# A change to a kernel

A Trainium2 kernel in Tile. Each change is traced through the code before it is run; then its result is given, and at the end why.

## The inputs

The reference program's inputs, by name, type and shape:

~~~text
L0_attn_a_x: float32 [4, 512, 256]
L0_attn_a_qkv_w: float32 [16, 48]
L0_attn_a_conv_w0: float32 [8, 1, 3, 3]
L0_attn_a_conv_b0: float32 [8]
L0_attn_a_conv_w1: float32 [8, 1, 3, 3]
L0_attn_a_conv_b1: float32 [8]
L0_attn_a_proj_w: float32 [16, 16]
L0_attn_a_proj_b: float32 [16]
L0_attn_a_ln_w: float32 [16]
L0_attn_a_ln_b: float32 [16]
L0_attn_b_w_qkv: float32 [768, 256]
L0_attn_b_b_qkv: float32 [768]
L0_ffn_gate_W_packed: int32 [2048, 128]
L0_ffn_gate_scales: float32 [2048, 8]
L0_ffn_up_W_packed: int32 [2048, 128]
L0_ffn_up_scales: float32 [2048, 8]
L0_ffn_down_W_packed: int32 [256, 1024]
L0_ffn_down_scales: float32 [256, 64]
~~~

## The kernel

This version passes the check below. Parts that the changes do not touch are left out, as marked.

~~~python
from contextlib import ExitStack
import numpy as np
import concourse.bass as bass
import concourse.tile as tile
from concourse import mybir
from concourse.masks import make_identity
from concourse._compat import with_exitstack
F32 = mybir.dt.float32
F16 = mybir.dt.float16
I32 = mybir.dt.int32
AF = mybir.ActivationFunctionType
ALU = mybir.AluOpType
AX = mybir.AxisListType
P = 128
B, H, W = 4, 512, 256
C = 16
HEADS, HD = 16, 16
MLP = 2048
NH = MLP // P
EPS = 1e-5
MASK = -1e30
def bcast(ap, axis, n):
    shape = list(ap.shape)
    shape.insert(axis, n)
    return ap.unsqueeze(axis).broadcast_to(shape)
# ... lines 26 to 51 left out
):
    nc = tc.nc
    PE_ONLY = {mybir.EngineType.PE}
    const = ctx.enter_context(tc.tile_pool(name="const", bufs=1, side="left"))
    wpool = ctx.enter_context(tc.tile_pool(name="wffn", bufs=1, side="left"))
    dram = ctx.enter_context(tc.tile_pool(name="dram", bufs=2, space=bass.MemoryType.DRAM))
    side = ctx.enter_context(tc.tile_pool(name="ps2", bufs=2, space=bass.MemoryType.PSUM))
    single = ctx.enter_context(tc.tile_pool(name="ps1", bufs=1, space=bass.MemoryType.PSUM))
    fbank = ctx.enter_context(tc.tile_pool(name="ps3", bufs=3, space=bass.MemoryType.PSUM))
    def pair(name):
        return side.tile([P, 2, 512], F32, tag="pair", name=name)
    def one(name):
        return single.tile([P, 512], F32, tag="one", name=name)
    ident = const.tile([P, P], F32, name="ident")
    make_identity(nc, ident)
    mhalf = const.tile([P, 8], F32, name="mhalf")
    nc.vector.memset(mhalf, -0.5)
    X = [const.tile([P, 4, W], F32, name=f"X{b}") for b in range(B)]
    Wf = {
        name: [[wpool.tile([P, 512], F32, name=f"{name}{par}_{q}") for q in range(4)] for par in range(2)]
        for name in ("g", "u", "d")
    }
    def inv_root(dst, var, scale=1.0):
        n = dst.shape[-1]
        nc.gpsimd.tensor_scalar(dst, var, scale, EPS, ALU.mult, ALU.add)
        nc.gpsimd.tensor_tensor(dst, dst, mhalf[:, 0:n], ALU.pow)
    def newton_root(y, var, t, scale):
        nc.vector.tensor_scalar(var, var, scale, EPS, ALU.mult, ALU.add)
        nc.vector.tensor_scalar(t.bitcast(I32), var.bitcast(I32), 1, None, ALU.logical_shift_right)
        nc.vector.tensor_scalar(y.bitcast(I32), t.bitcast(I32), -1.0, float(0x5F3759DF), ALU.mult, ALU.add)
        for _ in range(3):
            nc.vector.tensor_tensor(t, y, y, ALU.mult)
            nc.vector.scalar_tensor_tensor(t, t, -0.5, var, ALU.mult, ALU.mult)
            nc.vector.scalar_tensor_tensor(y, t, 1.5, y, ALU.add, ALU.mult)
    def window_consts(aw):
        c = {}
        wrep = aw.tile([P, 48], F32, name="wrep")
        nc.scalar.dma_start(out=wrep, in_=qkv_w.unsqueeze(0).broadcast_to([8, C, 48]))
        prep = aw.tile([P, C], F32, name="prep")
        nc.scalar.dma_start(out=prep, in_=proj_w.unsqueeze(0).broadcast_to([8, C, C]))
        sh = aw.tile([P, 3, 8], F32, name="sh")
        nc.scalar.dma_start(out=sh, in_=shift)
        cw = aw.tile([P, 2, 3, 3, 8], F32, name="cw")
        for k, src in enumerate((conv_w0, conv_w1)):
            nc.scalar.dma_start(
                out=cw[:, k].rearrange("p a b c -> p (a b c)"), in_=src.broadcast_to([P, 72])
            )
        lnw = aw.tile([P, C], F32, name="lnw")
        nc.gpsimd.dma_start(out=lnw, in_=ln_w.broadcast_to([P, C]))
        lnb = aw.tile([P, 4], F32, name="lnb")
        for c4 in range(4):
            nc.gpsimd.dma_start(
                out=lnb[32 * c4 : 32 * c4 + 32, :],
                in_=ln_b.rearrange("o (i c) -> o i c", c=4)[:, :, c4].broadcast_to([32, 4]),
            )
        cbcol = aw.tile([C, 1], F32, name="cbcol")
# ... lines 108 to 111 left out
        pbrow = aw.tile([1, C], F32, name="pbrow")
        nc.gpsimd.dma_start(out=pbrow, in_=proj_b)
        ones = aw.tile([C, P], F32, name="ones")
        nc.vector.memset(ones, 1.0)
        halves = aw.tile([P, 64, 2], F32, name="halves")
        iv = ident.rearrange("p (n t) -> p n t", t=2)
        nc.vector.tensor_tensor(halves[:, :, 0], iv[:, :, 0], iv[:, :, 1], ALU.add)
        nc.vector.tensor_scalar(halves[:, :, 0], halves[:, :, 0], 0.5, None, ALU.mult)
        nc.vector.tensor_copy(halves[:, :, 1], halves[:, :, 0])
        c.update(lnw=lnw, lnb=lnb, halves=halves.rearrange("p n t -> p (n t)"))
        yield c
        bw = aw.tile([P, 7, 8, 8], F32, name="bw")
        nc.vector.tensor_tensor(
            bw[:, 0:6],
            bcast(bcast(sh[:, 1, :], 1, 6), 3, 8),
            bcast(wrep.rearrange("p (g d) -> p g d", d=8), 2, 8),
            ALU.mult,
        )
        wc = aw.tile([P, 2, 3, 8], F32, name="wc")
        nc.vector.tensor_tensor(wc[:, 0], cw[:, 0, 1, :, :], bcast(wrep[:, 32:40], 1, 3), ALU.mult)
        nc.vector.tensor_tensor(wc[:, 1], cw[:, 1, :, 1, :], bcast(wrep[:, 40:48], 1, 3), ALU.mult)
        def spread(dst, mask, w8):
            nc.vector.tensor_tensor(dst, bcast(mask, 2, 8), bcast(w8, 1, 8), ALU.mult)
        spread(bw[:, 6], sh[:, 1, :], wc[:, 0, 1, :])
        for t in (0, 2):
            near = aw.tile([P, 8, 8], F32, name=f"near{t}")
            spread(near, sh[:, t, :], wc[:, 0, t, :])
            nc.vector.tensor_tensor(bw[:, 6], bw[:, 6], near, ALU.add)
        taps = aw.tile([P, 3, 8, 8], F32, name="taps")
        for t in range(3):
            spread(taps[:, t], sh[:, 1, :], wc[:, 1, 2 - t, :])
        c.update(bw=bw.rearrange("p g j d -> p (g j d)"), taps=taps.rearrange("p t j d -> p (t j d)"))
        yield c
        pm = aw.tile([P, 1], F32, name="pm")
        nc.vector.tensor_reduce(pm, prep, AX.X, ALU.add)
        nc.vector.tensor_scalar(pm, pm, 1.0 / C, None, ALU.mult)
        nc.vector.tensor_scalar(prep, prep, pm, None, ALU.subtract)
        pw = aw.tile([P, 8, C], F32, name="pw")
        nc.vector.tensor_tensor(pw, bcast(sh[:, 1, :], 2, C), bcast(prep, 1, 8), ALU.mult)
        bm = aw.tile([1, 1], F32, name="bm")
        nc.vector.tensor_reduce(bm, pbrow, AX.X, ALU.add)
        nc.vector.tensor_scalar(bm, bm, 1.0 / C, None, ALU.mult)
        nc.vector.tensor_scalar(pbrow, pbrow, bm, None, ALU.subtract)
        cbm = aw.tile([C, P], F32, name="cbm")
        nc.vector.tensor_scalar(cbm, ones, cbcol, None, ALU.mult)
        ps = one("pbp")
        nc.tensor.matmul(ps[:, 0:C], cbm, prep[0:C, :], start=True, stop=False)
        nc.tensor.matmul(ps[:, 0:C], ones[0:1, :], pbrow, start=False, stop=True)
        pb = aw.tile([P, C], F32, name="pb")
        nc.vector.tensor_copy(pb, ps[:, 0:C])
        c.update(pb=pb, pw=pw.rearrange("p j c -> p (j c)"))
        yield c
    def window_load(a2, b):
        xa = a2.tile([P, 8, P], F32, tag="xa", name=f"xa{b}")
        for s in range(8):
            eng = nc.sync if s % 2 == 0 else nc.scalar
            eng.dma_start(
                out=xa[:, s, :],
                in_=x[b].rearrange("(i s r) (h w) -> s i (r h) w", s=8, r=4, h=2)[s],
            )
        nc.sync.dma_start(out=X[b], in_=x[b].rearrange("(i p) w -> p i w", p=P))
        return xa
    def window_front(a1, a2, c, b, y, state):
        mv = a1.tile([P, 8, 2], F32, tag="mv", name=f"mva{b}")
        for s in range(8):
            st = a2.tile([P, 6], F32, tag="st", name=f"sta{b}_{s}")
            nc.vector.bn_stats(st, y[:, s, :])
            nc.vector.bn_aggr(mv[:, s, :], st)
        yield 3.5
        ps = one(f"pm{b}")
        mm = ps[:, 0:16].rearrange("p (s t) -> p s t", t=2)
        nc.tensor.matmul(ps[:, 0:16], c["halves"], mv.rearrange("p s t -> p (s t)"), start=True, stop=True)
        mean = a1.tile([P, 8], F32, tag="mean", name=f"mean{b}")
        nc.vector.tensor_scalar(mean, mm[:, :, 0], -1.0, None, ALU.mult)
        off = a1.tile([P, 8], F32, tag="off", name=f"off{b}")
        nc.vector.tensor_tensor(off, mv[:, :, 0], mean, ALU.add)
        nc.vector.tensor_tensor(off, off, off, ALU.mult)
        nc.vector.tensor_tensor(off, off, mm[:, :, 1], ALU.add)
        rs = a1.tile([P, 8], F32, tag="rs", name=f"rsa{b}")
        inv_root(rs, off)
        nc.gpsimd.tensor_tensor(mean, mean, rs, ALU.mult)
        for s in range(8):
            nc.scalar.activation(
                y[:, s, :], y[:, s, :], AF.Identity, bias=mean[:, s : s + 1], scale=rs[:, s : s + 1]
            )
        yield 5.5
        ps = pair(f"yTp{b}")
        for s in range(8):
            nc.tensor.transpose(ps[:, s // 4, (s % 4) * P : (s % 4 + 1) * P], y[:, s, :], ident)
        yT = a1.tile([P, 8, P], F32, tag="yT", name=f"yT{b}")
        nc.scalar.copy(yT.rearrange("p s q -> p (s q)"), ps.rearrange("p a q -> p (a q)"))
        yield 1.5
        T = a2.tile([P, 8, 8, 8, 8], F32, tag="T", name=f"T{b}")
        lp = one(f"lepe{b}")
        for u in range(4):
            ps = pair(f"qkv{b}_{u}")
            for a in range(2):
                s = 2 * u + a
                nc.tensor.matmul(ps[:, a, 0:448], yT[:, s, :], c["bw"], start=True, stop=True)
                t0, t1 = (1 if s == 0 else 0), (2 if s == 7 else 3)
                nc.tensor.matmul(
                    lp[:, (s - 1 + t0) * 64 : (s - 1 + t1) * 64],
                    yT[:, s, :],
                    c["taps"][:, t0 * 64 : t1 * 64],
                    start=s == 0,
                    stop=s == 7,
                    skip_group_check=True,
                )
            nc.scalar.copy(
                T[:, 0:7, 2 * u : 2 * u + 2].rearrange("p g a j d -> p g a (j d)"),
                ps[:, :, 0:448].rearrange("p a (g e) -> p g a e", g=7),
            )
            yield 0.5
        nc.scalar.copy(T[:, 7].rearrange("p s j d -> p (s j d)"), lp)
        state[b] = (y, T)
    def window_middle(a1, a2, c, b, state, fill=iter(())):
        y, T = state[b]
        att = a1.tile([P, 8, 8, C], F32, tag="att", name=f"att{b}")
        state[b] = (y, att)
        scale = 8.0 ** -0.5
        for br in (1, 0):
            def win(g):
                return T[:, g] if br == 0 else T[:, g].rearrange("p s j d -> p j s d")
            qv, kv, vv, lv = win(br), win(2 + br), win(4 + br), win(6 + br)
            av = (att if br == 0 else att.rearrange("p s j c -> p j s c"))[:, :, :, 8 * br : 8 * br + 8]
            sc = a1.tile([P, 64, 8], F32, tag="sc", name=f"sc{b}_{br}")
            for hf in range(2):
                tmp = a2.tile([P, 4, 8, 8, 8], F32, tag="tmp", name=f"tq{b}_{br}_{hf}")
                for k4 in range(4):
                    nc.vector.tensor_tensor(tmp[:, k4], qv, bcast(kv[:, :, 4 * hf + k4, :], 2, 8), ALU.mult)
                nc.vector.tensor_reduce(
                    sc[:, :, 4 * hf : 4 * hf + 4].rearrange("p w k -> p k w"),
                    tmp.rearrange("p k w q d -> p k (w q) d"),
                    AX.X,
                    ALU.add,
                )
                yield 4.9
            mx = a1.tile([P, 64], F32, tag="mx", name=f"mx{b}_{br}")
            nc.vector.tensor_reduce(mx, sc, AX.X, ALU.max)
            nc.vector.tensor_tensor(sc, sc, bcast(mx, 2, 8), ALU.subtract)
            nc.scalar.activation(sc, sc, AF.Exp, scale=scale)
            next(fill, None)
            sm = a1.tile([P, 64], F32, tag="sm", name=f"sm{b}_{br}")
            nc.vector.tensor_reduce(sm, sc, AX.X, ALU.add)
            nc.vector.reciprocal(sm, sm)
            nc.vector.tensor_tensor(sc, sc, bcast(sm, 2, 8), ALU.mult)
            yield 4.5
            scq = sc.rearrange("p (w q) k -> p w q k", w=8)
            for hf in range(2):
                ws = slice(4 * hf, 4 * hf + 4)
                tmp = a2.tile([P, 8, 4, 8, 8], F32, tag="tmp", name=f"tv{b}_{br}_{hf}")
                for k in range(8):
                    nc.vector.tensor_tensor(
                        tmp[:, k], bcast(scq[:, ws, :, k], 3, 8), bcast(vv[:, ws, k, :], 2, 8), ALU.mult
                    )
                nc.vector.tensor_tensor(tmp[:, 0:4], tmp[:, 0:4], tmp[:, 4:8], ALU.add)
                nc.vector.tensor_tensor(tmp[:, 0:2], tmp[:, 0:2], tmp[:, 2:4], ALU.add)
                nc.vector.tensor_tensor(tmp[:, 0], tmp[:, 0], tmp[:, 1], ALU.add)
                nc.vector.tensor_tensor(av[:, ws], tmp[:, 0], lv[:, ws], ALU.add)
                yield 5.3
    def window_back(a1, a2, c, b, state, hf):
        y, att = state[b]
        s4 = slice(4 * hf, 4 * hf + 4)
        attf = att.rearrange("p s j c -> p s (j c)")
        n = f"{b}_{hf}"
        if hf == 0:
            state[b, "zx"] = a1.tile([P, 4, W], F32, tag="zx", name=f"zx{b}")
        zx = state[b, "zx"]
        pss = pair(f"aTp{n}")
        ps = pss[:, 0, :]
        for s in range(4):
            nc.tensor.transpose(ps[:, s * P : (s + 1) * P], attf[:, 4 * hf + s], ident)
        aT = a1.tile([P, 4, P], F32, tag="aT", name=f"aT{n}")
        nc.scalar.copy(aT.rearrange("p s q -> p (s q)"), ps)
        yield 1.0
        ps = pss[:, 1, :]
        for s in range(4):
            nc.tensor.matmul(ps[:, s * P : (s + 1) * P], aT[:, s, :], c["pw"], start=True, stop=True)
        pr = a1.tile([P, 32, C], F32, tag="pr", name=f"pr{n}")
        nc.vector.tensor_tensor(pr, ps.rearrange("p (n c) -> p n c", c=C), bcast(c["pb"], 1, 32), ALU.add)
        sq = a2.tile([P, 32, C], F32, tag="sq", name=f"sqa{n}")
        nc.scalar.activation(sq, pr, AF.Square)
        ss = a2.tile([P, 32], F32, tag="ss", name=f"ss{n}")
        nc.vector.tensor_reduce(ss, sq, AX.X, ALU.add)
        root = a2.tile([P, 2, 32], F32, tag="root", name=f"root{n}")
        newton_root(root[:, 0], ss, root[:, 1], 1.0 / C)
        nc.vector.tensor_tensor(pr, pr, bcast(root[:, 0], 2, C), ALU.mult)
        nc.vector.tensor_tensor(pr, pr, bcast(c["lnw"], 1, 32), ALU.mult)
        z = a2.tile([P, 8, 4, C], F32, tag="sq", name=f"z{n}")
        nc.vector.tensor_tensor(
            z.rearrange("p j s c -> p s j c"),
            pr.rearrange("p (s j) c -> p s j c", s=4),
            y[:, s4].rearrange("p s (j c) -> p s j c", c=C),
            ALU.add,
        )
        yield 7.5
        ps = pair(f"zT{n}")
        for j in range(8):
            nc.tensor.transpose(
                ps[0:64, j // 4, (j % 4) * P : (j % 4 + 1) * P], z[:, j].rearrange("p s c -> p (s c)"), ident
            )
        zs = a2.tile([64, P, 8], F32, tag="zs", name=f"zs{n}")
        for k, copy in ((0, nc.scalar.copy), (1, nc.vector.tensor_copy)):
            copy(
                zs[:, :, 4 * k : 4 * k + 4].rearrange("q p j -> q j p"),
                ps[0:64, k, :].rearrange("q (j p) -> q j p", p=P),
            )
        for s in range(4):
            for cg in range(4):
                q = s * C + 4 * cg
                (nc.sync if cg % 2 == 0 else nc.scalar).dma_start(
                    out=zx[hf::2, cg, 64 * s : 64 * s + 64],
                    in_=zs[q : q + 4].rearrange("q (i e) j -> q i (e j)", i=16),
                )
        if hf == 1:
            yield 4.5
            for i in range(4):
                nc.vector.scalar_tensor_tensor(
                    X[b][:, i, :], zx[:, i, :], c["lnb"][:, i : i + 1], X[b][:, i, :], ALU.add, ALU.add
                )
            yield 0.0
        else:
            yield 1.5
    def dequant(take, temp):
        mats = {"g": (gate_p, gate_s), "u": (up_p, up_s), "d": (down_p, down_s)}
        for at, n in enumerate(("g0", "u0", "g1", "u1", "d0", "d1", "g2", "u2", "g3", "u3", "d2", "d3")):
            name, q = n[0], int(n[1])
            src, scl = mats[name]
            cols = slice(q * 512, (q + 1) * 512)
            pk = take(I32, f"pk{n}", at < 6, 0)
            nc.sync.dma_start(out=pk, in_=src[:, cols])
            sb = take(F32, f"sb{n}", at < 6, 1)
            for k in range(8):
                eng = nc.sync if k % 2 == 0 else nc.scalar
                eng.dma_start(out=sb[16 * k : 16 * k + 16, :], in_=scl[k : k + 1, cols].broadcast_to([16, 512]))
            w = temp.tile([P, 512], I32, tag="dw", name=f"dw{n}")
            nc.vector.tensor_scalar(w, pk, 12, 0x000F0000, ALU.logical_shift_left, ALU.bitwise_and)
            nc.vector.scalar_tensor_tensor(w, pk, 15, w, ALU.bitwise_and, ALU.bitwise_or)
            v = pk
            nc.vector.scalar_tensor_tensor(v, w, 3, w, ALU.logical_shift_left, ALU.bitwise_or)
            nc.vector.tensor_scalar(
                v, v, 9, 0x8E008E00 - (1 << 32), ALU.logical_shift_left, ALU.bitwise_and
            )
            halves16 = v.bitcast(F16).rearrange("p (n t) -> p n t", t=2)
            for par in range(2):
                nc.vector.scalar_tensor_tensor(
                    Wf[name][par][q], halves16[:, :, par], 16384.0, sb, ALU.mult, ALU.mult
                )
            yield 2.9
    def norm_rows(pool, b, name, out, first=4.5):
        xb = X[b]
        mv = pool.tile([P, 4, 2], F32, tag="mv", name=f"mv_{name}")
        for i in range(4):
            st = pool.tile([P, 6], F32, tag="st", name=f"st_{name}_{i}")
            nc.vector.bn_stats(st, xb[:, i, :])
            nc.vector.bn_aggr(mv[:, i, :], st)
        rs = pool.tile([P, 4], F32, tag="rs", name=f"rs_{name}")
        inv_root(rs, mv[:, :, 1])
        xT = pool.tile([P, 2, 512], F32, tag="xT", name=f"xT_{name}", bufs=3)
        ps = pair(f"xTp_{name}")
        for i in range(4):
            xn = pool.tile([P, 2, P], F32, tag="xn", name=f"xn_{name}_{i}")
            nc.vector.tensor_scalar(
                xn,
                xb[:, i, :].rearrange("p (j par) -> p par j", par=2),
                mv[:, i, 0:1],
                rs[:, i : i + 1],
                ALU.subtract,
                ALU.mult,
            )
            yield first if i == 0 else 0.6
            for par in range(2):
                nc.tensor.transpose(ps[:, par, i * P : (i + 1) * P], xn[:, par, :], ident)
        nc.scalar.copy(xT, ps)
        out.append(xT)
        yield 1.3
    def ffn(pool, ipool, b, xT, name, tanh, last):
        for half in range(2):
            inter = []
            for n in range(8 * half, 8 * half + 8):
                q, o = n // 4, (n % 4) * P
                pg = fbank.tile([P, 512], F32, tag="ps", name=f"pg_{name}_{n}")
                for par in range(2):
                    nc.tensor.matmul(
                        pg, Wf["g"][par][q][:, o : o + P], xT[:, par, :], start=par == 0, stop=par == 1
                    )
                gs = pool.tile([P, 512], F32, tag="gs", name=f"gs_{name}_{n}")
                if tanh:
                    nc.scalar.copy(gs, pg)
                    g2 = pool.tile([P, 512], F32, tag="g2", name=f"g2_{name}_{n}")
                    nc.scalar.activation(g2, gs, AF.Square, scale=0.044715 ** 0.5)
                    nc.vector.scalar_tensor_tensor(g2, g2, 1.0, gs, ALU.add, ALU.mult)
                    nc.scalar.activation(g2, g2, AF.Tanh, scale=0.7978845608028654)
                else:
                    nc.scalar.activation(gs, pg, AF.Gelu_apprx_tanh)
                yield
                pu = fbank.tile([P, 512], F32, tag="ps", name=f"pu_{name}_{n}")
                for par in range(2):
                    nc.tensor.matmul(
                        pu, Wf["u"][par][q][:, o : o + P], xT[:, par, :], start=par == 0, stop=par == 1
                    )
                it = ipool.tile([P, 512], F32, tag="it", name=f"it_{name}_{n}")
                if tanh:
                    gu = pool.tile([P, 512], F32, tag="gu", name=f"gu_{name}_{n}")
                    nc.vector.scalar_tensor_tensor(gu, pu, 0.5, gs, ALU.mult, ALU.mult)
                    nc.vector.scalar_tensor_tensor(it, g2, 1.0, gu, ALU.add, ALU.mult)
                else:
                    nc.vector.tensor_tensor(it, pu, gs, ALU.mult)
                inter.append(it)
                yield
            for i in range(4):
                po = fbank.tile([P, 512], F32, tag="ps", name=f"po_{name}_{half}_{i}")
                for k in range(8):
                    n = 8 * half + k
                    j, par = n // 2, n % 2
                    nc.tensor.matmul(
                        po[:, 0:W],
                        inter[k][:, i * P : (i + 1) * P],
                        Wf["d"][par][j // 2][:, (j % 2) * W : (j % 2 + 1) * W],
                        start=k == 0,
                        stop=k == 7,
                    )
                    if k % 4 == 3:
                        yield
                nc.vector.tensor_tensor(X[b][:, i, :], po[:, 0:W], X[b][:, i, :], ALU.add)
                if last and half == 1:
                    nc.sync.dma_start(out=out[b, i * P : (i + 1) * P, :], in_=X[b][:, i, :])
    def causal_consts(bc, c):
        wqk_t = bc.tile([P, 2, 2, HEADS, HD], F32, name="wqk_t")
        wv_t = bc.tile([P, 2, 256], F32, name="wv_t")
        nc.sync.dma_start(out=wv_t, in_=wv)
        bv_t = bc.tile([P, 256], F32, name="bv_t")
        nc.scalar.dma_start(out=bv_t, in_=bv.broadcast_to([P, 256]))
        bias_t = bc.tile([P, 512], F32, name="bias_t")
        rt = bc.tile([P, 4, 4, 32], F32, name="rt")
        mask = bc.tile([P, 512], F32, name="mask")
# ... lines 448 to 452 left out
        sq = bc.tile([P, 4, HEADS, 32], F32, name="sq")
        nc.vector.memset(sq, 0.0)
        sk = [bc.tile([P, HEADS, 32], F32, name=f"sk{i}") for i in range(2)]
# ... lines 456 to 458 left out
        V = bc.tile([P, 4, HEADS, 32], F32, name="V")
        nc.vector.memset(V, 0.0)
        nc.vector.memset(V[:, :, :, HD : HD + 1], 1.0)
        with tc.tile_pool(name="prep", bufs=1, side="left") as prep_pool:
            rows = prep_pool.tile([32, 4, 512], F32, name="rope_rows")
            nc.sync.dma_start(out=rows, in_=rope[0:32])
            brow = prep_pool.tile([1, 2, HEADS, HD], F32, name="brow")
# ... lines 466 to 472 left out
            for kind in range(2):
                w = prep_pool.tile([P, 2, HEADS, 32], F32, name=f"wraw{kind}")
# ... lines 475 to 478 left out
            one_row = prep_pool.tile([1, P], F32, name="one_row")
# ... lines 480 to 496 left out
        c.update(wqk=wqk_t, wv=wv_t, bv=bv_t, bias=bias_t, rt=rt, mask=mask, sq=sq, sk=sk, V=V)
    def causal_attention(b1, b2, b4, c, b, xT):
        sq, sk, v, rt = c["sq"], c["sk"], c["V"], c["rt"]
        qT = b1.tile([P, 4, 512], F32, tag="qT", name=f"qT{b}")
        kT = b1.tile([P, 4, 512], F32, tag="kT", name=f"kT{b}")
        def project(i):
            ps = pair(f"qkv_b{b}_{i}")
            rows = slice(i * P, (i + 1) * P)
            for par in range(2):
                nc.tensor.matmul(
                    ps[:, 0, :], xT[:, par, rows], c["wqk"][:, :, par], start=par == 0, stop=par == 1
                )
            for par in range(2):
                nc.tensor.matmul(
                    ps[:, 1, 0:256], xT[:, par, rows], c["wv"][:, par, :], start=par == 0, stop=par == 1
                )
            qb = b2.tile([P, 2, HEADS, HD], F32, tag="qb", name=f"qb{b}_{i}")
            nc.vector.tensor_tensor(qb.rearrange("p k h d -> p (k h d)"), ps[:, 0, :], c["bias"], ALU.add)
            nc.vector.tensor_tensor(
                v[:, i, :, 0:HD],
                ps[:, 1, 0:256].rearrange("p (h d) -> p h d", d=HD),
                c["bv"].rearrange("p (h d) -> p h d", d=HD),
                ALU.add,
            )
            for kind, dst in ((0, sq[:, i]), (1, sk[i % 2])):
                cos, sin = rt[:, 2 * kind, i, 0:HD], rt[:, 2 * kind + 1, i, 0:HD]
                turned = b4.tile([P, HEADS, 2, 8], F32, tag="turned", name=f"turned{b}_{i}_{kind}")
                for half in range(2):
                    nc.gpsimd.tensor_tensor(
                        turned[:, :, half],
                        qb[:, kind, :, 8 - 8 * half : 16 - 8 * half],
                        bcast(sin[:, 8 * half : 8 * half + 8], 1, HEADS),
                        ALU.mult,
                    )
                straight = b2.tile([P, HEADS, HD], F32, tag="straight", name=f"straight{b}_{i}_{kind}")
                nc.vector.tensor_tensor(straight, qb[:, kind], bcast(cos, 1, HEADS), ALU.mult)
                nc.vector.tensor_tensor(
                    dst[:, :, 0:HD], straight, turned.rearrange("p h a d -> p h (a d)"), ALU.add
                )
        def turn(i):
            rows = slice(i * P, (i + 1) * P)
            ps = pair(f"qkT{b}_{i}")
            for kind, src in ((0, sq[:, i]), (1, sk[i % 2])):
                flat = src.rearrange("p h d -> p (h d)")
                for g in range(4):
                    nc.tensor.transpose(ps[:, kind, g * P : (g + 1) * P], flat[:, g * P : (g + 1) * P], ident)
            nc.scalar.copy(qT[:, :, rows], ps[:, 0, :].rearrange("p (g q) -> p g q", g=4))
            nc.scalar.copy(kT[:, :, rows], ps[:, 1, :].rearrange("p (g q) -> p g q", g=4))
# ... lines 545 to 552 left out
        def maxima(g, tiles):
# ... lines 554 to 569 left out
            for hl in range(4):
                for i, at, n in places:
                    h = 4 * g + hl
                    junk = b2.tile([P, 512], F32, tag="junk", name=f"junk{b}_{i}_{h}")
# ... lines 574 to 591 left out
        def weights(g, tiles):
# ... lines 593 to 606 left out
            for k in range(2):
                e = b4.tile([P, 2, 512], F32, tag="e", name=f"e{b}_{g}_{tiles[0]}_{k}")
# ... lines 609 to 620 left out
        def values(g, tiles):
            if tiles[0] == 0:
                outs[g] = one(f"o{b}_{g}")
            for kt in tiles:
                n = 512 - kt * P
                for hl in range(4):
                    h0 = 32 * hl
                    e, at = es[g, kt, hl // 2]
                    nc.tensor.matmul(
                        outs[g][h0 : h0 + 32, kt * P : 512],
                        v[:, kt, 4 * g + hl, :],
                        e[:, hl % 2, at : at + n],
                        start=kt == 0,
                        stop=kt == 3,
                    )
            if tiles[-1] == 3:
                oT = b2.tile([P, 512], F32, tag="oT", name=f"oT{b}_{g}")
                nc.vector.tensor_copy(oT, outs[g])
                outs[g] = oT
        def finish(g):
# ... lines 641 to 644 left out
            inv = b2.tile([P, 4, 4], F32, tag="inv", name=f"inv{b}_{g}")
            nc.vector.reciprocal(inv, got[:, :, :, HD])
            o = b2.tile([P, 4, 4, HD], F32, tag="o", name=f"on{b}_{g}")
# ... lines 648 to 673 left out
    def weave(main, work, share):
        with tc.manual_schedule(engines=PE_ONLY):
            owed = 0.0
            for w in work:
                owed += w * share
                while owed >= 1.72:
                    owed -= 1.72
                    next(main, None)
            for _ in main:
                pass
    def last_on(engine):
        return next(i for i in reversed(nc.cur_bb.bb.instructions) if i.engine == engine)
    def drain(work):
        for _ in work:
            pass
    def along(work, other):
        for w in work:
            yield w + next(other, 0.0)
        for w in other:
            yield w
    def between(work, other):
        for w in work:
            yield w
            next(other, None)
        yield from other
    got, state = [], {}
    with ExitStack() as left:
        aw = left.enter_context(tc.tile_pool(name="aw", bufs=1, side="left"))
        a1 = left.enter_context(tc.tile_pool(name="a1", bufs=1, side="left"))
        a2 = left.enter_context(tc.tile_pool(name="a2", bufs=2, side="left"))
        f1 = ctx.enter_context(tc.tile_pool(name="f1", bufs=2, side="right"))
        i1 = ctx.enter_context(tc.tile_pool(name="i1", bufs=10, side="right"))
        def take(dt, name, early, k):
            pool, tag = (i1, "it") if early else (f1, ("g2", "gu")[k])
            return pool.tile([P, 512], dt, tag=tag, name=name)
        xa = window_load(a2, 0)
        made = window_consts(aw)
        words = dequant(take, a1)
        with tc.manual_schedule(engines={mybir.EngineType.PE, mybir.EngineType.DVE}):
            wconst = next(made)
            front = window_front(a1, a2, wconst, 0, xa, state)
            next(front)
            next(front)
            next(made)
            next(words)
            next(words)
            next(front)
            next(words)
            next(words)
            drain(front)
            y1 = window_load(a2, 1)
            middle = window_middle(a1, a2, wconst, 0, state, words)
            next(middle)
            next(made)
            for _ in range(8):
                next(middle)
            backs = [window_back(a1, a2, wconst, 0, state, hf) for hf in range(2)]
            next(backs[0])
            next(middle)
            next(backs[0])
            next(backs[1])
            next(backs[0])
            next(backs[1])
            front = window_front(a1, a2, wconst, 1, y1, state)
            next(backs[1])
            next(front)
            for step in backs + [middle]:
                drain(step)
            drain(norm_rows(f1, 0, "f0", got))
        for eng in (mybir.EngineType.DVE, mybir.EngineType.SP, mybir.EngineType.Activation):
            left.enter_context(tc.issue_after(last_on(eng)))
        def beside_window(b):
            middle = window_middle(a1, a2, wconst, b, state)
            if b == 1:
                yield from front
                middle = along(middle, words)
            other = iter(())
            if b + 1 < B:
                other = window_front(a1, a2, wconst, b + 1, window_load(a2, b + 1), state)
            yield from between(middle, other)
            for hf in range(2):
                yield from window_back(a1, a2, wconst, b, state, hf)
            yield from norm_rows(f1, b, f"f{b}", got)
        for b in range(3):
            weave(ffn(f1, i1, b, got[b], f"f{b}", False, False), beside_window(b + 1), 0.8 if b == 0 else 1.0)
    bc = ctx.enter_context(tc.tile_pool(name="bc", bufs=1, side="left"))
    cc, got2, mine, mem = {}, [], [], {}
    def beside_causal(b):
        if b == 0:
            yield from causal_consts(bc, cc)
            mem["b1"] = ctx.enter_context(tc.tile_pool(name="b1", bufs=1, side="left"))
            mem["b2"] = ctx.enter_context(tc.tile_pool(name="b2", bufs=2, side="left"))
            mem["b4"] = ctx.enter_context(tc.tile_pool(name="b4", bufs=4, side="left"))
            yield from norm_rows(f1, b, f"b{b}", mine)
        yield from causal_attention(mem["b1"], mem["b2"], mem["b4"], cc, b, mine[b])
        yield from norm_rows(f1, b, f"s{b}", got2)
        if b + 1 < B:
            yield from norm_rows(f1, b + 1, f"b{b + 1}", mine, 0.6)
    weave(ffn(f1, i1, 3, got[3], "f3", True, False), beside_causal(0), 0.85)
    for b in range(3):
        weave(ffn(f1, i1, b, got2[b], f"s{b}", True, True), beside_causal(b + 1), 0.9)
    weave(ffn(f1, i1, 3, got2[3], "s3", False, True), iter(()), 1.0)
def _constants():
    p = np.arange(P)[:, None, None] // C
    t = np.arange(3)[None, :, None]
    j = np.arange(8)[None, None, :]
    shift = (p == j + t - 1).astype(np.float32)
    inv = (1.0 / 10000.0 ** (np.arange(0, HD, 2, dtype=np.float32) / np.float32(HD))).astype(np.float32)
# ... lines 782 to 785 left out
    for half, sign in ((0, -1.0), (1, 1.0)):
# ... lines 787 to 792 left out
def _lay_out(inp):
# ... lines 794 to 797 left out
    turn = np.r_[8:16, 0:8]
# ... lines 799 to 809 left out
    def hidden(a):
        return asc(a.reshape(8, P, 2, -1).transpose(3, 0, 2, 1).reshape(-1, MLP))
    conv_b = np.concatenate([np.tile(got["attn_a_conv_b0"], 8), np.tile(got["attn_a_conv_b1"], 8)])
# ... lines 813 to 833 left out
def kernel(**inputs):
# ... lines 835 to 842 left out
    for name, a in laid.items():
        arrays[f"in_{name}_dram"] = a
        args.append(nc.dram_tensor(f"in_{name}_dram", a.shape, _mybir.dt.from_np(a.dtype), kind="ExternalInput").ap())
    args.append(nc.dram_tensor("out_0_dram", (B, H, W), _mybir.dt.float32, kind="ExternalOutput").ap())
# ... lines 847 to 851 left out
~~~

## The check

Each version is built for the chip and then run in the instruction-level simulator with its race detector on. The run must end, and the outputs must be finite and agree with the reference within bounds. A version can fail by a data race, a semaphore race, a deadlock, NaN or inf, wrong values, a read of memory that it has not written, or a refusal by the build. The simulator fills memory that was never written with NaN and refuses most reads of bytes that still belong to an earlier tile. Tile gives a tile its slot at its first write; tiles of one tag take their slots in the order in which the code first writes them, while other ready work may be reordered; a deadlock over slots is found when the kernel is built.

## Change 1, to the kernel above

~~~diff
--- before.py
+++ after.py
@@ -118,7 +118,7 @@
         nc.vector.tensor_tensor(halves[:, :, 0], iv[:, :, 0], iv[:, :, 1], ALU.add)
         nc.vector.tensor_scalar(halves[:, :, 0], halves[:, :, 0], 0.5, None, ALU.mult)
         nc.vector.tensor_copy(halves[:, :, 1], halves[:, :, 0])
-        c.update(lnw=lnw, lnb=lnb, halves=halves.rearrange("p n t -> p (n t)"))
+        c.update(lnb=lnb, halves=halves.rearrange("p n t -> p (n t)"))
         yield c
         bw = aw.tile([P, 7, 8, 8], F32, name="bw")
         nc.vector.tensor_tensor(
@@ -147,7 +147,12 @@
         nc.vector.tensor_scalar(pm, pm, 1.0 / C, None, ALU.mult)
         nc.vector.tensor_scalar(prep, prep, pm, None, ALU.subtract)
         pw = aw.tile([P, 8, C], F32, name="pw")
-        nc.vector.tensor_tensor(pw, bcast(sh[:, 1, :], 2, C), bcast(prep, 1, 8), ALU.mult)
+        nc.vector.tensor_tensor(
+            pw.rearrange("p j (c i) -> p j c i", c=4),
+            bcast(bcast(sh[:, 1, :], 2, 4), 3, 4),
+            bcast(prep.rearrange("p (i c) -> p c i", c=4), 1, 8),
+            ALU.mult,
+        )
         bm = aw.tile([1, 1], F32, name="bm")
         nc.vector.tensor_reduce(bm, pbrow, AX.X, ALU.add)
         nc.vector.tensor_scalar(bm, bm, 1.0 / C, None, ALU.mult)
@@ -158,19 +163,21 @@
         nc.tensor.matmul(ps[:, 0:C], cbm, prep[0:C, :], start=True, stop=False)
         nc.tensor.matmul(ps[:, 0:C], ones[0:1, :], pbrow, start=False, stop=True)
         pb = aw.tile([P, C], F32, name="pb")
-        nc.vector.tensor_copy(pb, ps[:, 0:C])
-        c.update(pb=pb, pw=pw.rearrange("p j c -> p (j c)"))
+        nc.vector.tensor_copy(pb.rearrange("p (c i) -> p c i", c=4), ps[:, 0:C].rearrange("p (i c) -> p c i", c=4))
+        lnp = aw.tile([P, C], F32, name="lnp")
+        nc.vector.tensor_copy(lnp.rearrange("p (c i) -> p c i", c=4), lnw.rearrange("p (i c) -> p c i", c=4))
+        c.update(lnw=lnp, pb=pb, pw=pw.rearrange("p j c -> p (j c)"))
         yield c
-    def window_load(a2, b):
+    def window_load(a2, b, eng=None):
         xa = a2.tile([P, 8, P], F32, tag="xa", name=f"xa{b}")
         for s in range(8):
-            eng = nc.sync if s % 2 == 0 else nc.scalar
-            eng.dma_start(
+            (nc.sync if s % 2 == 0 else eng or nc.sync).dma_start(
                 out=xa[:, s, :],
                 in_=x[b].rearrange("(i s r) (h w) -> s i (r h) w", s=8, r=4, h=2)[s],
             )
+        return xa
+    def rows_load(b):
         nc.sync.dma_start(out=X[b], in_=x[b].rearrange("(i p) w -> p i w", p=P))
-        return xa
     def window_front(a1, a2, c, b, y, state):
         mv = a1.tile([P, 8, 2], F32, tag="mv", name=f"mva{b}")
         for s in range(8):
@@ -224,114 +231,160 @@
             yield 0.5
         nc.scalar.copy(T[:, 7].rearrange("p s j d -> p (s j d)"), lp)
         state[b] = (y, T)
-    def window_middle(a1, a2, c, b, state, fill=iter(())):
+    def window_middle(a1, a2, c, b, state):
         y, T = state[b]
         att = a1.tile([P, 8, 8, C], F32, tag="att", name=f"att{b}")
         state[b] = (y, att)
         scale = 8.0 ** -0.5
-        for br in (1, 0):
-            def win(g):
-                return T[:, g] if br == 0 else T[:, g].rearrange("p s j d -> p j s d")
-            qv, kv, vv, lv = win(br), win(2 + br), win(4 + br), win(6 + br)
-            av = (att if br == 0 else att.rearrange("p s j c -> p j s c"))[:, :, :, 8 * br : 8 * br + 8]
-            sc = a1.tile([P, 64, 8], F32, tag="sc", name=f"sc{b}_{br}")
+        def half(hf):
+            return slice(4 * hf, 4 * hf + 4)
+        def flat(t):
+            return t.rearrange("p a b c -> p (a b c)")
+        def scores(br):
+            sc = a1.tile([P, 8, 8, 8], F32, tag="sc", name=f"sc{b}_{br}")
             for hf in range(2):
-                tmp = a2.tile([P, 4, 8, 8, 8], F32, tag="tmp", name=f"tq{b}_{br}_{hf}")
-                for k4 in range(4):
-                    nc.vector.tensor_tensor(tmp[:, k4], qv, bcast(kv[:, :, 4 * hf + k4, :], 2, 8), ALU.mult)
+                tmp = a1.tile([P, 4, 8, 64], F32, tag="tmp", name=f"tq{b}_{br}_{hf}")
+                if br == 0:
+                    nc.vector.tensor_tensor(
+                        tmp.rearrange("p w k (q d) -> p (w k) q d", d=8),
+                        bcast(T[:, 0, half(hf)].rearrange("p w q d -> p w (q d)"), 2, 8).rearrange(
+                            "p w k (q d) -> p w k q d", d=8),
+                        bcast(T[:, 2, half(hf)].rearrange("p w k d -> p (w k) d"), 2, 8),
+                        ALU.mult,
+                    )
+                else:
+                    nc.vector.tensor_tensor(
+                        tmp,
+                        bcast(flat(T[:, 1]), 1, 4),
+                        bcast(T[:, 3, half(hf)].rearrange("p k j d -> p k (j d)"), 2, 8),
+                        ALU.mult,
+                    )
+                dst = sc[:, half(hf)].rearrange("p w q k -> p w k q") if br == 0 else (
+                    sc[:, :, :, half(hf)].rearrange("p s j k -> p k s j"))
                 nc.vector.tensor_reduce(
-                    sc[:, :, 4 * hf : 4 * hf + 4].rearrange("p w k -> p k w"),
-                    tmp.rearrange("p k w q d -> p k (w q) d"),
-                    AX.X,
+                    dst, tmp.rearrange("p a b (c d) -> p a b c d", d=8), AX.X, ALU.add
+                )
+                yield 4.6
+            mx = a1.tile([P, 64], F32, tag="mx", name=f"mx{b}_{br}")
+            sk = sc.rearrange("p s j k -> p (s j) k")
+            nc.vector.tensor_reduce(mx, sk, AX.X, ALU.max)
+            nc.vector.tensor_tensor(sk, sk, bcast(mx, 2, 8), ALU.subtract)
+            order = "p s j k -> p s k j" if br == 0 else "p s j k -> p k s j"
+            e = a2.tile([P, 8, 8, 8], F32, tag="ek", name=f"ek{b}_{br}")
+            nc.scalar.activation(e, sc.rearrange(order), AF.Exp, scale=scale)
+            state[b, br] = e
+            yield 1.4
+        def values(br):
+            e = state[b, br]
+            sm = a1.tile([P, 8, 8], F32, tag="sm", name=f"sm{b}_{br}")
+            order = "p s k j -> p s j k" if br == 0 else "p k s j -> p s j k"
+            nc.vector.tensor_reduce(sm, e.rearrange(order), AX.X, ALU.add)
+            smf = sm.rearrange("p s j -> p (s j)")
+            nc.vector.reciprocal(smf, smf)
+            nc.vector.tensor_tensor(e, e, bcast(sm, 2, 8) if br == 0 else bcast(sm, 1, 8), ALU.mult)
+            yield 2.3
+            for hf in range(2):
+                tmp = a1.tile([P, 4, 8, 64] if br == 0 else [P, 8, 4, 64], F32, tag="tmp", name=f"tv{b}_{br}_{hf}")
+                if br == 0:
+                    nc.vector.tensor_tensor(
+                        tmp.rearrange("p w k (q d) -> p (w k) q d", d=8),
+                        bcast(flat(e[:, half(hf)]), 2, 8).rearrange("p (n q) d -> p n q d", q=8),
+                        bcast(T[:, 4, half(hf)].rearrange("p w k d -> p (w k) d"), 2, 8),
+                        ALU.mult,
+                    )
+                    part = lambda k: tmp[:, :, k]
+                else:
+                    nc.vector.tensor_tensor(
+                        tmp.rearrange("p k s (j d) -> p k (s j) d", d=8),
+                        bcast(e[:, :, half(hf)].rearrange("p k s j -> p k (s j)"), 3, 8),
+                        bcast(T[:, 5].rearrange("p k j d -> p k (j d)"), 2, 4).rearrange(
+                            "p k s (j d) -> p k s j d", d=8),
+                        ALU.mult,
+                    )
+                    part = lambda k: tmp[:, k]
+                for n in (4, 2, 1):
+                    nc.vector.tensor_tensor(part(slice(0, n)), part(slice(0, n)), part(slice(n, 2 * n)), ALU.add)
+                nc.vector.tensor_tensor(
+                    att[:, half(hf), :, 8 * br : 8 * br + 8],
+                    part(0).rearrange("p s (j d) -> p s j d", d=8),
+                    T[:, 6 + br, half(hf)],
                     ALU.add,
                 )
-                yield 4.9
-            mx = a1.tile([P, 64], F32, tag="mx", name=f"mx{b}_{br}")
-            nc.vector.tensor_reduce(mx, sc, AX.X, ALU.max)
-            nc.vector.tensor_tensor(sc, sc, bcast(mx, 2, 8), ALU.subtract)
-            nc.scalar.activation(sc, sc, AF.Exp, scale=scale)
-            next(fill, None)
-            sm = a1.tile([P, 64], F32, tag="sm", name=f"sm{b}_{br}")
-            nc.vector.tensor_reduce(sm, sc, AX.X, ALU.add)
-            nc.vector.reciprocal(sm, sm)
-            nc.vector.tensor_tensor(sc, sc, bcast(sm, 2, 8), ALU.mult)
-            yield 4.5
-            scq = sc.rearrange("p (w q) k -> p w q k", w=8)
+                yield 5.1
+        yield from scores(0)
+        yield from scores(1)
+        yield from values(0)
+        yield from values(1)
+    def window_back(a1, a2, c, b, state):
+        y, att = state[b]
+        attf = att.rearrange("p s j c -> p s (j c)")
+        zx = a1.tile([P, 4, W], F32, tag="zx", name=f"zx{b}")
+        ss = a1.tile([P, 2, 32], F32, tag="ss", name=f"ss{b}")
+        prs = {}
+        def project(hf):
+            n = f"{b}_{hf}"
+            pss = pair(f"aTp{n}")
+            ps = pss[:, 0, :]
+            for s in range(4):
+                nc.tensor.transpose(ps[:, s * P : (s + 1) * P], attf[:, 4 * hf + s], ident)
+            aT = a1.tile([P, 4, P], F32, tag="aT", name=f"aT{n}")
+            nc.scalar.copy(aT.rearrange("p s q -> p (s q)"), ps)
+            yield 1.2
+            ps = pss[:, 1, :]
+            for s in range(4):
+                nc.tensor.matmul(ps[:, s * P : (s + 1) * P], aT[:, s, :], c["pw"], start=True, stop=True)
+            yield 0.0
+            pr = prs[hf] = a2.tile([P, 32, C], F32, tag="pr", name=f"pr{n}")
+            nc.vector.tensor_tensor(pr, ps.rearrange("p (n c) -> p n c", c=C), bcast(c["pb"], 1, 32), ALU.add)
+            sq = a2.tile([P, 32, C], F32, tag="sq", name=f"sqa{n}")
+            nc.scalar.activation(sq, pr, AF.Square)
+            nc.vector.tensor_tensor(pr, pr, bcast(c["lnw"], 1, 32), ALU.mult)
+            nc.vector.tensor_reduce(ss[:, hf], sq, AX.X, ALU.add)
+            yield 1.8
+        def turn():
+            root = a1.tile([P, 2, 64], F32, tag="root", name=f"root{b}")
+            newton_root(root[:, 0], ss.rearrange("p a n -> p (a n)"), root[:, 1], 1.0 / C)
+            zs = []
             for hf in range(2):
-                ws = slice(4 * hf, 4 * hf + 4)
-                tmp = a2.tile([P, 8, 4, 8, 8], F32, tag="tmp", name=f"tv{b}_{br}_{hf}")
-                for k in range(8):
-                    nc.vector.tensor_tensor(
-                        tmp[:, k], bcast(scq[:, ws, :, k], 3, 8), bcast(vv[:, ws, k, :], 2, 8), ALU.mult
-                    )
-                nc.vector.tensor_tensor(tmp[:, 0:4], tmp[:, 0:4], tmp[:, 4:8], ALU.add)
-                nc.vector.tensor_tensor(tmp[:, 0:2], tmp[:, 0:2], tmp[:, 2:4], ALU.add)
-                nc.vector.tensor_tensor(tmp[:, 0], tmp[:, 0], tmp[:, 1], ALU.add)
-                nc.vector.tensor_tensor(av[:, ws], tmp[:, 0], lv[:, ws], ALU.add)
-                yield 5.3
-    def window_back(a1, a2, c, b, state, hf):
-        y, att = state[b]
-        s4 = slice(4 * hf, 4 * hf + 4)
-        attf = att.rearrange("p s j c -> p s (j c)")
-        n = f"{b}_{hf}"
-        if hf == 0:
-            state[b, "zx"] = a1.tile([P, 4, W], F32, tag="zx", name=f"zx{b}")
-        zx = state[b, "zx"]
-        pss = pair(f"aTp{n}")
-        ps = pss[:, 0, :]
-        for s in range(4):
-            nc.tensor.transpose(ps[:, s * P : (s + 1) * P], attf[:, 4 * hf + s], ident)
-        aT = a1.tile([P, 4, P], F32, tag="aT", name=f"aT{n}")
-        nc.scalar.copy(aT.rearrange("p s q -> p (s q)"), ps)
-        yield 1.0
-        ps = pss[:, 1, :]
-        for s in range(4):
-            nc.tensor.matmul(ps[:, s * P : (s + 1) * P], aT[:, s, :], c["pw"], start=True, stop=True)
-        pr = a1.tile([P, 32, C], F32, tag="pr", name=f"pr{n}")
-        nc.vector.tensor_tensor(pr, ps.rearrange("p (n c) -> p n c", c=C), bcast(c["pb"], 1, 32), ALU.add)
-        sq = a2.tile([P, 32, C], F32, tag="sq", name=f"sqa{n}")
-        nc.scalar.activation(sq, pr, AF.Square)
-        ss = a2.tile([P, 32], F32, tag="ss", name=f"ss{n}")
-        nc.vector.tensor_reduce(ss, sq, AX.X, ALU.add)
-        root = a2.tile([P, 2, 32], F32, tag="root", name=f"root{n}")
-        newton_root(root[:, 0], ss, root[:, 1], 1.0 / C)
-        nc.vector.tensor_tensor(pr, pr, bcast(root[:, 0], 2, C), ALU.mult)
-        nc.vector.tensor_tensor(pr, pr, bcast(c["lnw"], 1, 32), ALU.mult)
-        z = a2.tile([P, 8, 4, C], F32, tag="sq", name=f"z{n}")
-        nc.vector.tensor_tensor(
-            z.rearrange("p j s c -> p s j c"),
-            pr.rearrange("p (s j) c -> p s j c", s=4),
-            y[:, s4].rearrange("p s (j c) -> p s j c", c=C),
-            ALU.add,
-        )
-        yield 7.5
-        ps = pair(f"zT{n}")
-        for j in range(8):
-            nc.tensor.transpose(
-                ps[0:64, j // 4, (j % 4) * P : (j % 4 + 1) * P], z[:, j].rearrange("p s c -> p (s c)"), ident
-            )
-        zs = a2.tile([64, P, 8], F32, tag="zs", name=f"zs{n}")
-        for k, copy in ((0, nc.scalar.copy), (1, nc.vector.tensor_copy)):
-            copy(
-                zs[:, :, 4 * k : 4 * k + 4].rearrange("q p j -> q j p"),
-                ps[0:64, k, :].rearrange("q (j p) -> q j p", p=P),
-            )
-        for s in range(4):
-            for cg in range(4):
-                q = s * C + 4 * cg
-                (nc.sync if cg % 2 == 0 else nc.scalar).dma_start(
-                    out=zx[hf::2, cg, 64 * s : 64 * s + 64],
-                    in_=zs[q : q + 4].rearrange("q (i e) j -> q i (e j)", i=16),
-                )
-        if hf == 1:
-            yield 4.5
+                pr = prs[hf]
+                nc.vector.tensor_tensor(pr, pr, bcast(root[:, 0, 32 * hf : 32 * hf + 32], 2, C), ALU.mult)
+                z = a2.tile([P, 8, C, 4], F32, tag="sq", name=f"z{b}_{hf}")
+                nc.vector.tensor_tensor(
+                    z.rearrange("p j (c i) s -> p s j c i", c=4),
+                    pr.rearrange("p (s j) (c i) -> p s j c i", s=4, c=4),
+                    y[:, 4 * hf : 4 * hf + 4].rearrange("p s (j i c) -> p s j c i", j=8, c=4),
+                    ALU.add,
+                )
+                zs.append(z)
+            state[b, "z"] = zs
+            yield 5.0
+        def move(hf):
+            n = f"{b}_{hf}"
+            z = state[b, "z"][hf]
+            ps = pair(f"zT{n}")
+            for j in range(8):
+                nc.tensor.transpose(
+                    ps[0:64, j // 4, (j % 4) * P : (j % 4 + 1) * P],
+                    z[:, j].rearrange("p c s -> p (c s)"),
+                    ident,
+                )
+            zs = a2.tile([64, P, 8], F32, tag="zs", name=f"zs{n}")
+            at = ps[0:64].rearrange("q a (j p) -> q (a j) p", p=P)
+            for k, copy in ((0, nc.scalar.copy), (1, nc.vector.tensor_copy)):
+                copy(zs[:, 64 * k : 64 * k + 64, :].rearrange("q p j -> q j p"), at[:, :, 64 * k : 64 * k + 64])
+            zd = dram.tile([4, 16, 16, 64], F32, tag="zd", name=f"zd{n}")
+            nc.sync.dma_start(out=zd.rearrange("c m n e -> (c m) (n e)"), in_=zs.rearrange("q p j -> q (p j)"))
+            for c4 in range(4):
+                nc.sync.dma_start(
+                    out=zx[32 * c4 + hf : 32 * c4 + 32 : 2].rearrange("n i (s e) -> n (i s) e", s=4),
+                    in_=zd[c4].rearrange("m n e -> n m e"),
+                )
+        def add():
             for i in range(4):
                 nc.vector.scalar_tensor_tensor(
                     X[b][:, i, :], zx[:, i, :], c["lnb"][:, i : i + 1], X[b][:, i, :], ALU.add, ALU.add
                 )
-            yield 0.0
-        else:
-            yield 1.5
+        return project, turn, move, add
     def dequant(take, temp):
         mats = {"g": (gate_p, gate_s), "u": (up_p, up_s), "d": (down_p, down_s)}
         for at, n in enumerate(("g0", "u0", "g1", "u1", "d0", "d1", "g2", "u2", "g3", "u3", "d2", "d3")):
@@ -341,9 +394,7 @@
             pk = take(I32, f"pk{n}", at < 6, 0)
             nc.sync.dma_start(out=pk, in_=src[:, cols])
             sb = take(F32, f"sb{n}", at < 6, 1)
-            for k in range(8):
-                eng = nc.sync if k % 2 == 0 else nc.scalar
-                eng.dma_start(out=sb[16 * k : 16 * k + 16, :], in_=scl[k : k + 1, cols].broadcast_to([16, 512]))
+            nc.sync.dma_start(out=sb, in_=scl[:, cols].unsqueeze(1).broadcast_to([8, 16, 512]))
             w = temp.tile([P, 512], I32, tag="dw", name=f"dw{n}")
             nc.vector.tensor_scalar(w, pk, 12, 0x000F0000, ALU.logical_shift_left, ALU.bitwise_and)
             nc.vector.scalar_tensor_tensor(w, pk, 15, w, ALU.bitwise_and, ALU.bitwise_or)
@@ -706,7 +757,7 @@
         def take(dt, name, early, k):
             pool, tag = (i1, "it") if early else (f1, ("g2", "gu")[k])
             return pool.tile([P, 512], dt, tag=tag, name=name)
-        xa = window_load(a2, 0)
+        xa = window_load(a2, 0, nc.scalar)
         made = window_consts(aw)
         words = dequant(take, a1)
         with tc.manual_schedule(engines={mybir.EngineType.PE, mybir.EngineType.DVE}):
@@ -719,40 +770,52 @@
             next(words)
             next(front)
             next(words)
-            next(words)
+            rows_load(0)
             drain(front)
             y1 = window_load(a2, 1)
-            middle = window_middle(a1, a2, wconst, 0, state, words)
+            rows_load(1)
+            middle = window_middle(a1, a2, wconst, 0, state)
             next(middle)
             next(made)
-            for _ in range(8):
+            for _ in range(9):
                 next(middle)
-            backs = [window_back(a1, a2, wconst, 0, state, hf) for hf in range(2)]
-            next(backs[0])
+            project, turn, move, add = window_back(a1, a2, wconst, 0, state)
+            first, second = project(0), project(1)
+            next(first)
             next(middle)
-            next(backs[0])
-            next(backs[1])
-            next(backs[0])
-            next(backs[1])
-            front = window_front(a1, a2, wconst, 1, y1, state)
-            next(backs[1])
-            next(front)
-            for step in backs + [middle]:
-                drain(step)
+            next(first)
+            next(second)
+            next(first)
+            next(second)
+            next(second)
+            drain(turn())
+            move(0)
+            move(1)
+            next(words)
+            add()
             drain(norm_rows(f1, 0, "f0", got))
+            drain(middle)
         for eng in (mybir.EngineType.DVE, mybir.EngineType.SP, mybir.EngineType.Activation):
             left.enter_context(tc.issue_after(last_on(eng)))
         def beside_window(b):
             middle = window_middle(a1, a2, wconst, b, state)
             if b == 1:
-                yield from front
+                yield from window_front(a1, a2, wconst, 1, y1, state)
                 middle = along(middle, words)
             other = iter(())
             if b + 1 < B:
                 other = window_front(a1, a2, wconst, b + 1, window_load(a2, b + 1), state)
+                rows_load(b + 1)
             yield from between(middle, other)
+            project, turn, move, add = window_back(a1, a2, wconst, b, state)
             for hf in range(2):
-                yield from window_back(a1, a2, wconst, b, state, hf)
+                yield from project(hf)
+            yield from turn()
+            for hf in range(2):
+                move(hf)
+                yield 1.5
+            yield 6.0
+            add()
             yield from norm_rows(f1, b, f"f{b}", got)
         for b in range(3):
             weave(ffn(f1, i1, b, got[b], f"f{b}", False, False), beside_window(b + 1), 0.8 if b == 0 else 1.0)
~~~

### Trace

1. Hunks in order.
 - `window_consts`: `lnw` leaves the first `c.update`. `pw`, `pb` and a new `lnp` take channel order (c i) instead of (i c).
 - `window_load`: takes `eng`. The load of `X[b]` moves to `rows_load`.
 - `window_middle`: no `fill`; now `scores(0)`, `scores(1)`, `values(0)`, `values(1)`. `tmp` moves to `a1` (one slot); new tag `ek` in `a2`.
 - `window_back`: returns `project, turn, move, add`. `pr` goes to `a2`; `ss` and `root` go to `a1`. `zx` is filled through a DRAM tile `zd`.
 - `dequant`: one DMA fills `sb`.
 - Prologue: `range(8)` becomes `range(9)`, the calls to `next(words)` move, and `drain(middle)` stands last.
 - `beside_window`: drives the new functions.

2. Channel order. `pw[p, j, 4c+i]` takes `prep[p, 4i+c]`; both inputs have shape [128, 8, 4, 4]. `pb` and `lnp` are permuted by the same pair of patterns. The matmul for `pb` still uses the unpermuted `prep`, and only the copy out of PSUM permutes. `c["lnw"]` is set before the third `yield c`, and the third `next(made)` comes before any `project`. Consistent.

3. Are the scores right? For br 0, `tmp[w,k,q,d]` = q[w,q,d]·k[w,k,d], reduced over d into `sc` viewed as w k q. For br 1, `tmp[k,s,j,d]` uses `T[:, 1]` at (s,j) and `T[:, 3]` at (k,j), reduced into `sc` viewed as k s j. `e` is [s,k,j] for br 0 and [k,s,j] for br 1; `sm` is broadcast at axis 2 and axis 1 respectively. These agree. Some operands of one instruction are written with different shapes but equal element counts, such as [128,4,512] beside [128,4,8,64]. The Trainium skill does not say how a builder treats that, so nothing rests on it.

4. Values. br 0 multiplies `e[w,k,q]` by `T[:, 4]`[w,k,d], and the adds of 4, 2 and 1 fold axis k. br 1 multiplies `e[k,s,j]` by `T[:, 5]`[k,j,d] and folds the leading axis. The last add writes `att[:, half(hf), :, 8 * br : 8 * br + 8]`. So a row group s of `att` is complete only after both `values(0)` and `values(1)` have passed its half.

5. Count the yields of the new `window_middle`. `scores` yields 4.6 twice and 1.4 once, three in all. `values` yields 2.3 once and 5.1 twice (that `yield` is inside `for hf`), also three. The total is 12:
 - 1–3 `scores(0)`, 4–6 `scores(1)`;
 - 7 softmax of br 0, 8 `values(0)` hf 0, 9 `values(0)` hf 1;
 - 10 softmax of br 1, 11 `values(1)` hf 0, 12 `values(1)` hf 1.

6. Run the prologue against that list. `next(middle)` is number 1. `for _ in range(9): next(middle)` makes numbers 2 to 10. After number 10, `att[:, :, :, 0:8]` is written for all eight s, and `att[:, :, :, 8:16]` is written nowhere. The next call is `next(first)`, which runs `project(0)` to its first yield: `nc.tensor.transpose(ps[:, s * P : (s + 1) * P], attf[:, 4 * hf + s], ident)` for s = 0..3. `attf[:, 0]` is 128 columns, j·16 + ch, of which ch 8..15 belong to br 1.

7. Question: does some earlier instruction write those bytes? The only writer of channels 8..15 is the last add in `values(1)`; number 11 comes with the `next(middle)` after `next(first)`. `att` for b = 0 is the first tile of its tag in `a1`, so no earlier batch left values there. The transposes therefore read eight of every sixteen columns unwritten.

8. Could scheduling put the write first? The region is under `tc.manual_schedule(engines={mybir.EngineType.PE, mybir.EngineType.DVE})`, and dependencies follow traced accesses. A read traced before the write makes the write wait for the read, never the reverse. No schedule repairs it.

9. The second half. `next(second)` runs the transposes of `attf[:, 4..7]` after number 11, which wrote only s 0..3 of br 1. Number 12 runs only at `drain(middle)`, after `turn()`, `move`, `add()` and `norm_rows`. Those transposes read unwritten channels as well. As a cross-check on the old count: the old middle had 10 yields and 1 + 8 = 9 preceded `backs[0]`, leaving only the last half, so its first half was complete. The new 12 with 10 before leaves two steps undone, which confirms the count.

10. Where the bytes go: the transpose output is copied to `aT`, multiplied by `pw`, squared, and ends in `X[0]` through `zx`. NaN fill would spread through the matmul over all channels of the affected rows, but the offending access itself is the transpose.

11. Remaining places. In `move`, q = 16c + 4i + s, so `zd[c, m, n, e]` has m = 4i + s. `zx[32 * c4 + hf : 32 * c4 + 32 : 2]` is 16 partitions, with free index (i s) e. That matches the old destination 32·c + 2n + hf, column group i, offset 64s. The write and read of `zd` go through a tracked DRAM tile, so the read waits on the write's completion; the Trainium skill says the queue alone would not order them.

12. `y` as `p s (j i c) -> p s j c i` matches `pr` in (c i) order and `z` as `p s j c i`. Tag `sq` is first written in the order sqa0, sqa1, z0, z1 on two slots. Both sums into `ss` precede z0. Closed.

13. `sb` gets 8 × 16 × 512 from `scl`, with row k repeated on 16 partitions, the same content as the eight old DMAs.

14. Words: four steps run in the prologue (g0, u0, g1, u1), and d0, d1 run in the first steps of `along`. With share 0.8, the first `po` matmul needs 17 resumes of `main`, about 36 units of work. The front of batch 1 (about 12.5) plus two middle steps of about 7.5 gives about 27.5, so d0 and d1 are traced before their use.

15. `beside_window` exhausts `middle` through `between` before `project`, so batches 1 to 3 lack the fault of steps 6 and 9. Space: `tmp` loses 8 KiB, `ek` adds 4 KiB and `pr` adds 2 KiB; a net fall.

16. Weighing: one fault was found, certain on every schedule. In batch 0 the PE transposes of `att` read channels 8..15 before any instruction has written them, through `range(9)` against a generator of twelve steps. The forecast is a read of never-written memory at the first `project(0)` transpose; if the simulator let that read through, NaN would be the later sign.

Verdict before the run: it reads memory that it has not written, or goes out of bounds (chance of passing: 3 in 100).

### Result

The version produced NaN or inf.

~~~text
NonfiniteError: aTp0_0_369 has 32768 nan elements, 50%
~~~

## Trying a fix

Steps 6 to 9 found it. `aTp0_0_369` is the tile of the first `project(0)` transposes; 32768 = 64 partitions × 512 columns, the channels 8..15 of step 6, half of one bank. A tenth loop pass runs number 11 first; the `next(middle)` already there then supplies number 12.

~~~diff
--- before.py
+++ after.py
@@ -778,5 +778,5 @@
             next(middle)
             next(made)
-            for _ in range(9):
+            for _ in range(10):
                 next(middle)
             project, turn, move, add = window_back(a1, a2, wconst, 0, state)
~~~

Eleven steps now precede `next(first)`, so all channels of s 0..3 are written; the twelfth precedes `next(second)`, so s 4..7 are too. `drain(middle)` only ends the generator. No tile is added and the tile order within each tag stays the same. The remaining risk is a fault that the NaN hid, in the `zd` reads and writes or in d0 and d1, now traced among the `it` tiles; recounting both found none. Chance of passing: 86 in 100.

The patched version passed the check.

The run confirms that eleven steps before `next(first)` and twelve before `next(second)` are enough, and the check found no further fault in the patched version; that version was not run on a chip. The patch cures the fault and, apart from this count, keeps every hunk of the change. Step 12 now stands where step 11 stood, after the first transposes. No run tested the `zd` or `sb` hunks alone.

## Why change 1 failed

A read traced before its producer gets no dependency on it, so nothing makes it wait for the data. Before the change, nine of the ten steps of `middle` came before `backs[0]`, and the last step wrote only the second half of `att`, which `project`'s predecessor read later.

A chip would be harmed too: it would transpose leftover bytes, giving wrong values, though no chip was run.

The trace in hindsight. The forecast was right about the cause. Steps 5, 6 and 7 decided it, and they hold.

The message reports NaN in the transposes' PSUM result, not a refused read; step 16 allowed for that with "NaN would be the later sign". The result settles that the simulator let the SBUF read through.

Step 9's second fault, `project(1)` reading before number 12, is absent from the patched version: its twelfth step is the `next(middle)` before `next(second)`. Step 3's doubt about operand shapes is settled for this build and simulator, since the patched version keeps those lines and its values agree with the reference.

To carry over. When a generator driven by a fixed number of `next` calls is rewritten, recount its yields and check which slices each consumer needs before the call that reads them.
